# A change to a kernel

A Trainium2 kernel in Tile for eight cores. Each change is traced through the code before it is run; then its result is given, and at the end why.

## The inputs

From the reference program:

~~~python
kernel_name = 'mk_adj_ffn_d1_adj_r2_2548f5'
_drawn_inputs = setup_float32
def setup_float32(seed: int=0):
    np.random.seed(seed)
    _w = jnp.asarray
    def _rec_inputs():
        import jax
        import jax.numpy as jnp
        _gk = jax.random.key(0)
        x = -0.0002928 + 1 * jax.random.normal(jax.random.fold_in(_gk, 1), (8192, 128), jnp.float32)
        _w = (1.0 + jnp.arange(8192, dtype=jnp.float32)) ** (-0.5)
        _w = _w / _w.mean()
        _pij = jnp.clip(0.000488281 * _w[:, None] * _w[None, :], 0.0, 1.0)
        _a = jax.random.uniform(jax.random.fold_in(_gk, 2), (8192, 8192)) < _pij
        _a = jnp.logical_or(_a, jnp.eye(8192, dtype=bool))
        _af = _a.astype(jnp.float32)
        _af = _af * jax.random.uniform(jax.random.fold_in(_gk, 3), (8192, 8192), jnp.float32, 0.05, 6.10351e-05)
        adj = _af
        return (x, adj)
    x, adj = _rec_inputs()
    def _L0_gnn_setup():
        import jax, jax.numpy as jnp
        import numpy as np
        N_NODES = 8192
        D_FEAT = 128
        key = jax.random.key(0)
        k1, k2, k3, k4 = jax.random.split(key, 4)
        X = jax.random.normal(k1, (N_NODES, D_FEAT), dtype=jnp.float32)
        A_hat = jax.random.uniform(k2, (N_NODES, N_NODES), dtype=jnp.float32) / N_NODES
        w = jax.random.uniform(k3, (N_NODES,), dtype=jnp.float32)
        W_agg = jax.random.normal(k4, (D_FEAT, D_FEAT), dtype=jnp.float32) / np.sqrt(D_FEAT)
        return {'X': X, 'A_hat': A_hat, 'w': w, 'W_agg': W_agg}
    _L0_gnn_all = _L0_gnn_setup()
    _L0_gnn_in = {k: v for k, v in _L0_gnn_all.items() if k in ('w', 'W_agg')}
    del _L0_gnn_all
    def _L0_ffn_setup():
        import jax, jax.numpy as jnp
        import numpy as np
        C = 128
        HID = 512
        E = 8
        TEMP = 1.0
        key = jax.random.key(0)
        ks = jax.random.split(key, 7)
        x = jax.random.normal(ks[0], (8, 8192, C), dtype=jnp.float32)
        W1 = jax.random.normal(ks[1], (C, HID), dtype=jnp.float32) * 0.02
        b1 = jnp.zeros((HID,), dtype=jnp.float32)
        Wg = jax.random.normal(ks[2], (HID, E), dtype=jnp.float32) * 0.02
        bg = jnp.zeros((E,), dtype=jnp.float32)
        Wd = jax.random.normal(ks[3], (E, HID, C), dtype=jnp.float32) * 0.02
        bd = jnp.zeros((E, C), dtype=jnp.float32)
        return {'x': x, 'W1': W1, 'b1': b1, 'Wg': Wg, 'bg': bg, 'Wd': Wd, 'bd': bd}
    _L0_ffn_all = _L0_ffn_setup()
    _L0_ffn_in = {k: v for k, v in _L0_ffn_all.items() if k in ('W1', 'b1', 'Wg', 'bg', 'Wd', 'bd')}
    del _L0_ffn_all
    return {'x': x, 'adj': adj, 'L0_gnn_w': _L0_gnn_in['w'], 'L0_gnn_W_agg': _L0_gnn_in['W_agg'], 'L0_ffn_W1': _L0_ffn_in['W1'], 'L0_ffn_b1': _L0_ffn_in['b1'], 'L0_ffn_Wg': _L0_ffn_in['Wg'], 'L0_ffn_bg': _L0_ffn_in['bg'], 'L0_ffn_Wd': _L0_ffn_in['Wd'], 'L0_ffn_bd': _L0_ffn_in['bd']}
def setup_float32(seed=0):
    import zlib
    import numpy as np
    out = dict(_drawn_inputs(seed))
    spreads = {'L0_ffn_b1': (0.0, 0.8), 'L0_ffn_bg': (0.0, 0.594), 'L0_ffn_bd': (0.0, 0.8)}
    factors = {'L0_ffn_W1': 6.929, 'L0_ffn_Wg': 6.729, 'L0_ffn_Wd': 8.0}
    for name, (base, spread) in spreads.items():
        noise = np.random.default_rng([zlib.crc32(name.encode()), seed]).standard_normal(out[name].shape)
        drawn = base * np.exp(spread * noise) if base else spread * noise
        out[name] = jnp.asarray(drawn.astype(out[name].dtype))
    for name, factor in factors.items():
        out[name] = (out[name] * factor).astype(out[name].dtype)
    return out
def setup_inputs():
    return {k: jnp.asarray(v).astype(jnp.bfloat16) for k, v in setup_float32(0).items()}
~~~

## The kernel

This version passes the check below.

~~~python
import heapq
import random
import numpy as np
import concourse.bass as bass
import concourse.tile as tile
from concourse import mybir
from concourse.libnrt import (
    PhysicalAddress,
    get_dma_mask_from_physical,
    logical_to_physical_core_id,
)
F32 = mybir.dt.float32
BF16 = mybir.dt.bfloat16
F16 = mybir.dt.float16
I32 = mybir.dt.int32
U32 = mybir.dt.uint32
ACTF = mybir.ActivationFunctionType
ALU = mybir.AluOpType
AX = mybir.AxisListType
N = 8192
D = 128
HID = 512
E = 8
ROWS = N // 8
NT = ROWS // 128
EPS = 1e-5
GROUPS = [list(range(8))]
MAXR = 256
TRIES = 600
XN_ENG = "AVG"
APOOL, ATPOOL = 6, 5
NS = 8
CHUNKS = [(0, 2, 512), (2, 2, 512), (4, 2, 512), (6, 1, 512), (7, 1, 512)]
LOADS = [(0, 16), "a", (16, 16), "a", (32, 16), "a", (48, 16), "a", "a", "wd"]
class Plan:
    HOP = 0.17
    def __init__(self, free, slots):
        self.ops, self.free, self.slots = [], dict(free), dict(slots)
    def add(self, eng, dur, prio, emit, deps=(), acq=(), rel=(), after=0.0, lat=0.0):
        op = dict(eng=eng, dur=dur, emit=emit, acq=acq, rel=rel, after=after, lat=lat,
                  deps=[d for d in deps if d is not None], at=len(self.ops))
        self.ops.append(op)
        return op
    def simulate(self, prio, limit):
        ops, hop = self.ops, self.HOP
        start, ready = [None] * len(ops), {}
        free, slots, rels = dict(self.free), dict(self.slots), []
        todo = sorted(range(len(ops)), key=lambda i: prio[i])
        now = end = 0.0
        while todo:
            while rels and rels[0][0] <= now + 1e-9:
                slots[heapq.heappop(rels)[1]] += 1
            nxt = rels[0][0] if rels else 1e18
            busy, left = set(), []
            for i in todo:
                op = ops[i]
                eng = op["eng"]
                if eng in busy:
                    left.append(i)
                    continue
                r = ready.get(i)
                if r is None:
                    r = op["after"]
                    for d in op["deps"]:
                        s = start[d["at"]]
                        if s is None:
                            r = None
                            break
                        r = max(r, s + d["dur"] + d["lat"] + (hop if d["eng"] != eng else 0.0))
                    if r is not None:
                        ready[i] = r
                if r is not None:
                    r = max(r, free[eng])
                    if r <= now + 1e-9 and all(slots[p] > 0 for p in op["acq"]):
                        for p in op["acq"]:
                            slots[p] -= 1
                        start[i] = now
                        free[eng] = done = now + op["dur"]
                        end = max(end, done)
                        for p in op["rel"]:
                            heapq.heappush(rels, (done + hop, p))
                            nxt = min(nxt, done + hop)
                        nxt = min(nxt, done)
                        busy.add(eng)
                        continue
                    if r > now + 1e-9:
                        nxt = min(nxt, r)
                if eng == "SP":
                    busy.add(eng)
                left.append(i)
            todo = left
            if todo:
                now = max(nxt, now + 1e-6)
                if now > limit:
                    return 1e9, start
        return end, start
    def run(self, tries):
        ops = self.ops
        tail = [0.0] * len(ops)
        for op in reversed(ops):
            tail[op["at"]] += op["dur"]
            for d in op["deps"]:
                tail[d["at"]] = max(tail[d["at"]], tail[op["at"]] + self.HOP + d["lat"])
        prio = [i - 1e6 if op["eng"] == "SP" else -tail[i] for i, op in enumerate(ops)]
        movable = [i for i, op in enumerate(ops) if op["eng"] != "SP"]
        best, start = self.simulate(prio, 1e6)
        rnd = random.Random(1)
        for _ in range(tries):
            cand = list(prio)
            for i in rnd.sample(movable, rnd.choice((3, 10, 40))):
                cand[i] += rnd.gauss(0, rnd.choice((1, 4, 10)))
            end, s = self.simulate(cand, best)
            if end <= best:
                best, start, prio = end, s, cand
        assert best < 1e6, "the plan cannot run"
        return sorted(ops, key=lambda op: (start[op["at"]], op["at"]))
def input_shard_spec():
    return {
        "adj": (("core_a", "core_b", "hbm"), None),
        "L0_gnn_w": (("core_a", "core_b", "hbm"),),
    }
def kernel(tc, ins, outs):
    nc = tc.nc
    x, adj = ins["x"], ins["adj"]
    out = outs[0]
    ET = mybir.EngineType
    ident_dram = nc.inline_tensor(np.eye(128, dtype=np.float32), name="ident_c")
    iota_dram = nc.inline_tensor(
        np.tile(np.arange(8, dtype=np.float32), (128, 1)), name="iota_c"
    )
    from contextlib import ExitStack
    with ExitStack() as es:
        ep = es.enter_context
        const = ep(tc.sbuf_pool(name="const", bufs=1))
        apool = ep(tc.sbuf_pool(name="apool", bufs=APOOL))
        atpool = ep(tc.sbuf_pool(name="atpool", bufs=ATPOOL))
        wk = ep(tc.sbuf_pool(name="wk", bufs=3))
        sm = ep(tc.sbuf_pool(name="sm", bufs=3))
        zp = ep(tc.sbuf_pool(name="zp", bufs=3))
        ps_y = ep(tc.psum_pool(name="ps_y", bufs=2))
        ps_e = ep(tc.psum_pool(name="ps_e", bufs=2))
        ps_h = ep(tc.psum_pool(name="ps_h", bufs=2))
        ps_m = ep(tc.psum_pool(name="ps_m", bufs=2))
        ep(tc.manual_schedule(engines={ET.PE, ET.Activation, ET.DVE, ET.SP, ET.Pool}))
        pid_a = nc.scalar.partition_id()
        pid_s = nc.sync.partition_id()
        pid_g = nc.gpsimd.partition_id()
        xq = x.rearrange("(q r) d -> q r d", q=4)
        xo = const.tile([128, NS, D], BF16, name="xo")
        for q in range(4):
            eng, pid = ((nc.scalar, pid_a), (nc.sync, pid_s))[q % 2]
            eng.dma_start(
                out=xo[32 * q : 32 * q + 32].rearrange("p (c e) d -> p c (e d)", e=2),
                in_=xq[q, bass.ds(pid * (32 * NS), 32 * NS), :].rearrange(
                    "(c j e) d -> j c (e d)", j=32, e=2
                ),
            )
        ident = const.tile([128, 128], F32, name="ident")
        nc.scalar.dma_start(out=ident[:], in_=ident_dram[:])
        xs = const.tile([128, 64, D], BF16, name="xs")
        def load_xs(t0, n):
            for q in range(4):
                nc.sync.dma_start(
                    out=xs[32 * q : 32 * q + 32, t0 : t0 + n, :].rearrange(
                        "p (c e) d -> p c (e d)", e=2
                    ),
                    in_=xq[q, 32 * t0 : 32 * (t0 + n), :].rearrange(
                        "(c j e) d -> j c (e d)", j=32, e=2
                    ),
                )
        a_tiles = []
        def load_a(ci, f0):
            t0, nt, F = CHUNKS[ci]
            a = apool.tile([128, 4096], BF16, name="a")
            for q in range(4):
                nc.sync.dma_start(
                    out=a[32 * q : 32 * q + 32, 0 : nt * 4 * F].rearrange(
                        "p (g f) -> p g f", f=F
                    ),
                    in_=adj[
                        t0 * 128 : (t0 + nt) * 128,
                        q * 2048 + f0 : q * 2048 + f0 + F,
                    ].rearrange("(i g) f -> i g f", i=32),
                )
            a_tiles.append(a)
        PIECES = [
            (ci, f0) for ci in range(len(CHUNKS)) for f0 in range(0, 2048, CHUNKS[ci][2])
        ]
        xr = const.tile([128, NT, D], BF16, name="xr")
        gw = const.tile([128, NT], BF16, name="gw")
        wagg = const.tile([128, D], BF16, name="wagg")
        w1 = const.tile([128, HID], BF16, name="w1")
        b1 = const.tile([128, 4], BF16, name="b1")
        wg = const.tile([128, 4, E], BF16, name="wg")
        bg1 = const.tile([1, E], BF16, name="bg1")
        ones = const.tile([1, 128], BF16, name="ones")
        b1o = const.tile([1, HID], BF16, name="b1o")
        b1r = const.tile([1, 4, 128], BF16, name="b1r")
        bd = const.tile([E, D], BF16, name="bd")
        wd = const.tile([128, E, 4, D], BF16, name="wd")
        iota8 = const.tile([128, 8], F32, name="iota8")
        mhalf = const.tile([128, 8], F32, name="mhalf")
        nc.gpsimd.memset(mhalf[:], -0.5)
        warm = const.tile([128, 512], BF16, name="warm")
        nc.vector.memset(warm[:], 0.0)
        one = const.tile([128, 1], F32, name="one")
        nc.vector.memset(one[:], 1.0)
        nc.vector.memset(ones[:], 1.0)
        nc.scalar.activation(one[:], one[:], ACTF.Sqrt)
        pool_loads = [
            (xr[:, t0 : t0 + nt, :].rearrange("p t d -> p (t d)"),
             x[bass.ds(pid_g * ROWS + t0 * 128, nt * 128), :].rearrange(
                 "(p t) d -> p (t d)", t=nt))
            for t0, nt, _ in CHUNKS
        ] + [
            (gw[:, t0 : t0 + nt],
             ins["L0_gnn_w"][t0 * 128 : (t0 + nt) * 128].rearrange("(p t) -> p t", t=nt))
            for t0, nt, _ in CHUNKS
        ]
        for o_, i_ in pool_loads:
            nc.gpsimd.dma_start(out=o_, in_=i_)
        def load_weights():
            nc.gpsimd.dma_start(out=wagg[:], in_=ins["L0_gnn_W_agg"][:, :])
            nc.gpsimd.dma_start(out=w1[:], in_=ins["L0_ffn_W1"][:, :])
            nc.gpsimd.dma_start(
                out=b1[:], in_=ins["L0_ffn_b1"][:].rearrange("(p h) -> p h", h=4)
            )
            nc.gpsimd.dma_start(
                out=wg[:], in_=ins["L0_ffn_Wg"][:, :].rearrange("(p h) e -> p h e", h=4)
            )
            nc.gpsimd.dma_start(
                out=bg1[:], in_=ins["L0_ffn_bg"][:].unsqueeze(0)
            )
            nc.gpsimd.dma_start(out=bd[:], in_=ins["L0_ffn_bd"][:, :])
            nc.gpsimd.dma_start(out=b1o[:], in_=ins["L0_ffn_b1"][:].unsqueeze(0))
            nc.gpsimd.dma_start(out=iota8[:], in_=iota_dram[:])
        def rstd(dst, var, n):
            ve = sm.tile([128, 8], F32, name="ve")
            nc.gpsimd.tensor_scalar(ve[:, 0:n], var, EPS, None, ALU.add)
            nc.gpsimd.tensor_tensor(dst, ve[:, 0:n], mhalf[:, 0:n], ALU.pow)
        st_own = const.tile([128, 2 * NS], F32, name="st_own")
        bs_o = const.tile([128, NS, 6], F32, name="bs_o")
        mv_o = const.tile([128, NS, 2], F32, name="mv_o")
        def bn(src, bs, lo, hi):
            for t in range(lo, hi):
                nc.vector.bn_stats(bs[:, t, :], src[:, t, :])
        def aggr(bs, mv, lo, hi):
            for t in range(lo, hi):
                nc.vector.bn_aggr(mv[:, t, :], bs[:, t, :])
        def root(mv, st, lo, hi):
            nc.vector.tensor_scalar(st[:, lo:hi], mv[:, lo:hi, 1], EPS, None, ALU.add)
            nc.scalar.activation(st[:, lo:hi], st[:, lo:hi], ACTF.Sqrt)
        def finish(mv, st, n, lo, hi):
            nc.vector.reciprocal(st[:, lo:hi], st[:, lo:hi])
            nc.vector.scalar_tensor_tensor(
                st[:, n + lo : n + hi], mv[:, lo:hi, 0], -1.0, st[:, lo:hi],
                ALU.mult, ALU.mult,
            )
        bn(xo, bs_o, 0, NS)
        aggr(bs_o, mv_o, 0, NS)
        root(mv_o, st_own, 0, NS)
        finish(mv_o, st_own, NS, 0, NS)
        pst = ps_m.tile([128, 128], F32, name="pst", tag="m")
        nc.tensor.transpose(pst[0 : 2 * NS, :], st_own[:], ident[:])
        st_snd = const.tile([2 * NS, 128], F32, name="st_snd")
        nc.vector.tensor_copy(st_snd[:], pst[0 : 2 * NS, :])
        identb = const.tile([128, 128], F16, name="identb")
        at_tiles = {}
        def transpose_a(i, part, parts):
            ci, f0 = PIECES[i]
            t0, nt, F = CHUNKS[ci]
            n = nt * 4 * F
            if part == 0:
                at_tiles[i] = atpool.tile([128, 4096], BF16, name="at")
            c = F // 64 // parts
            src = a_tiles[i][:, 0:n].bitcast(I32).rearrange(
                "p (b c i) -> p b c i", b=nt * 4, c=F // 64
            )
            dst = at_tiles[i][:, 0:n].bitcast(I32).rearrange(
                "p (c b i) -> p b c i", c=F // 64, b=nt * 4
            )
            cs = slice(part * c, part * c + c)
            nc.vector.transpose(dst[:, :, cs, :], src[:, :, cs, :])
        pw = ps_y.tile([128, 512], F32, name="pw", tag="py")
        for i in range(12):
            nc.tensor.matmul(pw[:], warm[:, 0:128], warm[:], start=True, stop=True)
        xn = const.tile([128, 64, D], F16, name="xn")
        st_all = const.tile([128, 8, 2 * NS], F32, name="st_all")
        def normalise(t):
            r, k = t // NS, t % NS
            rr, nb = st_all[:, r, k : k + 1], st_all[:, r, NS + k : NS + k + 1]
            if XN_ENG[t % len(XN_ENG)] == "A":
                nc.scalar.activation(
                    xn[:, t, :], xs[:, t, :], ACTF.Identity, bias=nb, scale=rr
                )
            else:
                eng = nc.gpsimd if XN_ENG[t % len(XN_ENG)] == "G" else nc.vector
                eng.tensor_scalar(
                    xn[:, t, :], xs[:, t, :], rr, nb, ALU.mult, ALU.add
                )
        st_rcv = const.tile([2 * NS, 8, 128], F32, name="st_rcv")
        with tc.collective(replica_groups=GROUPS, shared_outs=[st_rcv[:]], sems=1) as cc:
            (rs,) = cc.sems
            inc = cc.remote_dma_broadcast_einops(
                st_rcv[:], st_snd[:], remote_sem=rs, repeat="R p f -> S p R f"
            )
            cc.wait_inc(rs, inc, acquire=[st_rcv[:]])
        load_weights()
        nc.scalar.activation(identb[:], ident[:], ACTF.Copy)
        w1p = const.tile([128, 4, 128], BF16, name="w1p")
        b1f = const.tile([128, 4], F32, name="b1f")
        st_r = const.tile([128, 16], F32, name="st_r")
        th = const.tile([128, NT], F32, name="th")
        sg = const.tile([128, NT], F32, name="sg")
        oms = const.tile([128, NT], F32, name="oms")
        al = const.tile([128, NT], F32, name="al")
        be = const.tile([128, NT], F32, name="be")
        base = const.tile([128, NT, D], F32, name="base")
        osb = const.tile([128, NT, D], BF16, name="osb")
        plan = Plan(
            dict(SP=4.4, V=9.0, A=9.0, P=12.0, G=13.0),
            dict(a=APOOL, at=ATPOOL, py=2, ph=2, pe=2, m=2, z=3),
        )
        add = plan.add
        piece_ld, xs_ld = [], {}
        def add_xs(t0, n, prio):
            op = add("SP", n * 0.0993, prio, lambda: load_xs(t0, n), lat=2.0, after=2.5)
            for t in range(t0, t0 + n):
                xs_ld[t] = op
        def add_piece(i):
            ci, f0 = PIECES[i]
            _, nt, F = CHUNKS[ci]
            piece_ld.append(
                add("SP", max(2.25, nt * F * 0.0031), 0, lambda: load_a(ci, f0),
                    acq=["a"], lat=2.0)
            )
        for what in LOADS:
            if what == "wd":
                wd_ld = add(
                    "SP", 3.2, 0,
                    lambda: nc.sync.dma_start(
                        out=wd[:],
                        in_=ins["L0_ffn_Wd"][:, :, :].rearrange(
                            "e (p h) d -> p e h d", h=4
                        ),
                    ),
                    lat=2.0,
                )
            elif what == "a":
                add_piece(len(piece_ld))
            else:
                add_xs(*what, 0)
        while len(piece_ld) < len(PIECES):
            add_piece(len(piece_ld))
        def gather_pe():
            pst2 = ps_m.tile([128, 8, 2 * NS], F32, name="pst2", tag="m")
            for r in range(8):
                nc.tensor.transpose(
                    pst2[:, r, :], st_rcv[:, r, :], ident[0 : 2 * NS, 0 : 2 * NS]
                )
            hold["pst2"] = pst2
        hold = {}
        g1 = add("P", 0.5, -3, gather_pe, acq=["m"], after=15.0)
        g2 = add(
            "V", 0.2, -3, lambda: nc.vector.tensor_copy(st_all[:], hold["pst2"][:]),
            [g1], rel=["m"],
        )
        xn_op = {}
        for t in range(64):
            xn_op[t] = add(
                XN_ENG[t % len(XN_ENG)],
                dict(A=0.387, G=0.421, V=0.25)[XN_ENG[t % len(XN_ENG)]], -2,
                lambda t=t: normalise(t),
                [xs_ld[t], g2], after=10.6,
            )
        bs_r = const.tile([128, NT, 6], F32, name="bs_r")
        mv_r = const.tile([128, NT, 2], F32, name="mv_r")
        pr = [
            add("V", 0.404, 0.5 + j / 8, lambda j=j: bn(xr, bs_r, 2 * j, 2 * j + 2))
            for j in range(4)
        ]
        pr.append(add("V", 0.85, 0.9, lambda: (
            aggr(bs_r, mv_r, 0, NT),
            nc.vector.tensor_scalar(st_r[:, 0:8], mv_r[:, :, 1], EPS, None, ALU.add),
        ), pr))
        pr_a = add("A", 0.1, -2, lambda: nc.scalar.activation(
            st_r[:, 0:8], st_r[:, 0:8], ACTF.Sqrt), [pr[-1]])
        pr_v = add("V", 0.3, 0.5, lambda: finish(mv_r, st_r, 8, 0, 8), [pr_a])
        pr_t = add("A", 1.4, 0.4, lambda: nc.scalar.activation(
            th[:], gw[:], ACTF.Tanh, scale=0.5), [pr_a] + [xn_op[t] for t in range(60, 64)])
        def coeffs():
            nc.gpsimd.tensor_scalar(sg[:], th[:], 0.5, 0.5, ALU.mult, ALU.add)
            nc.gpsimd.tensor_scalar(oms[:], th[:], -0.5, 0.5, ALU.mult, ALU.add)
            nc.gpsimd.tensor_mul(al[:], oms[:], st_r[:, 0:8])
            nc.gpsimd.tensor_scalar(al[:], al[:], 1.0, None, ALU.add)
            nc.gpsimd.tensor_mul(be[:], oms[:], st_r[:, 8:16])
        pr_c = add("G", 1.2, 0.4, coeffs, [pr_t, pr_v])
        def base_t(t):
            nc.gpsimd.tensor_scalar(
                base[:, t, :], xr[:, t, :], al[:, t : t + 1], be[:, t : t + 1],
                ALU.mult, ALU.add,
            )
        base_op = [
            add("G", 0.43, 0.45 + t * 0.5, lambda t=t: base_t(t), [pr_c])
            for t in range(NT)
        ]
        def weights_pool():
            nc.gpsimd.tensor_copy(w1p[:], w1[:].rearrange("c (p h) -> c h p", h=4))
            nc.gpsimd.tensor_copy(b1f[:], b1[:])
            nc.gpsimd.tensor_copy(b1r[:], b1o[:].rearrange("o (p h) -> o h p", h=4))
        w_op = add("G", 1.3, 0.3, weights_pool, [xn_op[t] for t in range(60, 64)])
        def add_ffn(ci, py, last, prev2):
            t0, nt, F = CHUNKS[ci]
            R = nt * 128
            pr0 = 100 * ci + 50
            st = {}
            tail = ci == len(CHUNKS) - 1
            def yt_():
                yt = wk.tile([128, MAXR], BF16, name="yt")
                nc.scalar.activation(
                    yt[:, 0:R].rearrange("p (t i b) -> p b t i", t=nt, b=4),
                    py["t"][:, 0:R].rearrange("p (b t i) -> p b t i", t=nt, b=4),
                    ACTF.Copy,
                )
                st["yt"] = yt
            o_yt = add("A", 0.05 + 0.107 * nt, pr0, yt_, [last, prev2], rel=["py"])
            def agg_():
                st["pa"] = pa = ps_m.tile([128, MAXR], F32, name="pa", tag="m")
                for k in range(nt):
                    sl = slice(128 * k, 128 * k + 128)
                    nc.tensor.matmul(
                        pa[:, sl], st["yt"][:, sl], wagg[:], start=True, stop=True
                    )
            o_agg = add("P", 0.13 * nt, pr0, agg_, [o_yt], acq=["m"])
            def relu_():
                st["t1"] = t1 = wk.tile([128, MAXR], F32, name="t1")
                for k in range(nt):
                    sl = slice(128 * k, 128 * k + 128)
                    nc.scalar.activation(
                        t1[:, sl], st["pa"][:, sl], ACTF.Relu,
                        scale=sg[:, t0 + k : t0 + k + 1],
                    )
            o_relu = add("A", 0.251 * nt, pr0, relu_, [o_agg, pr_c], rel=["m"])
            def x1_():
                st["x1"] = x1 = wk.tile([128, MAXR], F32, name="x1")
                nc.vector.tensor_add(
                    x1[:, 0:R], st["t1"][:, 0:R],
                    base[:, t0 : t0 + nt, :].rearrange("p t d -> p (t d)"),
                )
                bs = sm.tile([128, 2, 6], F32, name="bs")
                st["mv"] = mv = sm.tile([128, 2, 2], F32, name="mv")
                for k in range(nt):
                    nc.vector.bn_stats(bs[:, k, :], x1[:, 128 * k : 128 * k + 128])
                for k in range(nt):
                    nc.vector.bn_aggr(mv[:, k, :], bs[:, k, :])
            o_x1 = add("V", 0.32 + 0.41 * nt, pr0, x1_,
                       [o_relu] + base_op[t0 : t0 + nt])
            def pow_():
                st["r2"] = r2 = sm.tile([128, 4], F32, name="r2")
                rstd(r2[:, 0:nt], st["mv"][:, 0:nt, 1], nt)
            o_pow = add("G", 0.63 + 0.16 * nt, pr0 - 60, pow_, [o_x1])
            def xn2_():
                st["xn2"] = xn2 = wk.tile([128, MAXR], F16, name="xn2")
                for k in range(nt):
                    sl = slice(128 * k, 128 * k + 128)
                    (nc.vector if tail else nc.gpsimd).tensor_scalar(
                        xn2[:, sl], st["x1"][:, sl], st["mv"][:, k, 0:1],
                        st["r2"][:, k : k + 1], ALU.subtract, ALU.mult,
                    )
            if tail:
                o_xn2 = add("V", 0.256 * nt, pr0, xn2_, [o_pow])
            else:
                o_xn2 = add("G", 0.421 * nt, pr0 - 60, xn2_, [o_pow])
            def tr_():
                st["pt"] = pt = ps_m.tile([128, MAXR], F16, name="pt", tag="m")
                for k in range(nt):
                    sl = slice(128 * k, 128 * k + 128)
                    nc.tensor.transpose(pt[:, sl], st["xn2"][:, sl], identb[:])
            o_tr = add("P", 0.13 * nt, pr0, tr_, [o_xn2], acq=["m"])
            def xT_():
                st["xT"] = xT = wk.tile([128, MAXR], F16, name="xT")
                nc.scalar.activation(xT[:, 0:R], st["pt"][:, 0:R], ACTF.Copy)
            o_xT = add("A", 0.05 + 0.107 * nt, pr0, xT_, [o_tr], rel=["m"])
            g = 512 // R
            gelus = []
            for h0 in range(0, 4, g):
                def w1_(h0=h0):
                    st["ph", h0] = ph = ps_h.tile([128, 512], F32, name="ph")
                    for j in range(g):
                        if tail:
                            nc.tensor.matmul(
                                ph[:, R * j : R * j + R],
                                b1r[:, h0 + j, :], ones[:], start=True, stop=False,
                            )
                        nc.tensor.matmul(
                            ph[:, R * j : R * j + R], w1p[:, h0 + j, :],
                            st["xT"][:, 0:R], start=not tail, stop=True,
                        )
                def gelu_(h0=h0):
                    if "hs" not in st:
                        st["hs"] = wk.tile([128, 4, MAXR], F16, name="hs")
                    if tail:
                        assert g == 4
                        nc.scalar.activation(
                            st["hs"][:, :, 0:R],
                            st["ph", h0][:].rearrange("p (h n) -> p h n", h=4),
                            ACTF.Gelu,
                        )
                        return
                    for j in range(g):
                        nc.scalar.activation(
                            st["hs"][:, h0 + j, 0:R],
                            st["ph", h0][:, R * j : R * j + R], ACTF.Gelu,
                            bias=b1f[:, h0 + j : h0 + j + 1],
                        )
                o_w1 = add("P", 0.5 if tail else 0.3, pr0, w1_, [o_xT, w_op], acq=["ph"])
                gelus.append(
                    add("A", 0.5 if tail else g * (0.144 + 0.107 * nt), pr0, gelu_, [o_w1], rel=["ph"])
                )
            def gate_():
                st["pg"] = pg = ps_m.tile([128, 2, E], F32, name="pg", tag="m")
                for k in range(nt):
                    nc.tensor.matmul(
                        pg[:, k, :], ones[:], bg1[:], start=True, stop=False
                    )
                    for h in range(4):
                        nc.tensor.matmul(
                            pg[:, k, :], st["hs"][:, h, 128 * k : 128 * k + 128],
                            wg[:, h, :], start=False, stop=h == 3,
                        )
            o_gate = add("P", 0.3 * nt, pr0, gate_, gelus, acq=["m"])
            def max_():
                st["mx"] = mx = sm.tile([128, 2, 8], F32, name="mx")
                st["ix"] = ix = sm.tile([128, 2, 8], U32, name="ix")
                for k in range(nt):
                    nc.vector.max(mx[:, k, :], st["pg"][:, k, :])
                for k in range(nt):
                    nc.vector.max_index(ix[:, k, :], mx[:, k, :], st["pg"][:, k, :])
            o_max = add("V", 0.13 + 0.18 * nt, pr0, max_, [o_gate])
            def onehot_(eng):
                ixf = sm.tile([128, 2, 1], F32, name="ixf")
                eng.tensor_copy(ixf[:, 0:nt], st["ix"][:, 0:nt, 0:1])
                st["oh"] = oh = sm.tile([128, 2, E], F32, name="oh")
                for k in range(nt):
                    eng.tensor_scalar(
                        oh[:, k, :], iota8[:], ixf[:, k, :], None, ALU.is_equal
                    )
            if tail:
                o_oh = add("V", 0.3, pr0, lambda: onehot_(nc.vector), [o_max])
            else:
                o_oh = add("G", 0.3 + 0.19 * nt, pr0, lambda: onehot_(nc.gpsimd), [o_max])
            def nmx_():
                st["nmx"] = nmx = sm.tile([128, 2, 1], F32, name="nmx")
                nc.gpsimd.tensor_scalar(
                    nmx[:, 0:nt], st["mx"][:, 0:nt, 0:1], -0.5, None, ALU.mult
                )
            o_nmx = add("G", 0.2, pr0, nmx_, [o_max])
            def tanh_():
                st["et"] = et = sm.tile([128, 2, E], F32, name="et")
                for k in range(nt):
                    nc.scalar.activation(
                        et[:, k, :], st["pg"][:, k, :], ACTF.Tanh,
                        bias=st["nmx"][:, k, :], scale=0.5,
                    )
            o_tanh = add("A", 0.16 * nt, pr0, tanh_, [o_nmx], rel=["m"])
            def dn_():
                st["dn"] = dn = sm.tile([128, 2, E], F32, name="dn")
                nc.gpsimd.tensor_scalar(
                    dn[:, 0:nt], st["et"][:, 0:nt], -1.0, 1.0, ALU.mult, ALU.add
                )
            o_dn = add("G", 0.2, pr0, dn_, [o_tanh])
            def sum_exp_():
                dn = st["dn"]
                nc.vector.reciprocal(dn[:, 0:nt], dn[:, 0:nt])
                ex = sm.tile([128, 2, E], F32, name="ex")
                st["p"] = sme = sm.tile([128, 2, 1], F32, name="sme")
                for k in range(nt):
                    nc.vector.scalar_tensor_tensor(
                        ex[:, k], st["et"][:, k], 1.0, dn[:, k],
                        ALU.add, ALU.mult, accum_out=sme[:, k],
                    )
                nc.vector.reciprocal(sme[:, 0:nt], sme[:, 0:nt])
            o_p = add("V", 0.52 + 0.09 * nt, pr0, sum_exp_, [o_dn])
            def mb_():
                st["mb"] = mb = sm.tile([128, 2, E], F16, name="mb")
                nc.gpsimd.tensor_copy(mb[:, 0:nt], st["oh"][:, 0:nt])
            o_mb = add("G", 0.2, pr0, mb_, [o_oh])
            def pm_():
                st["pm"] = pm = ps_m.tile([128, MAXR], F16, name="pm", tag="m")
                for k in range(nt):
                    nc.tensor.transpose(
                        pm[0:E, 128 * k : 128 * k + 128], st["mb"][:, k, :], identb[:]
                    )
            o_pm = add("P", 0.13 * nt, pr0, pm_, [o_mb], acq=["m"])
            def mT_():
                st["mT"] = mT = sm.tile([E, MAXR], F16, name="mT")
                nc.scalar.activation(mT[:, 0:R], st["pm"][0:E, 0:R], ACTF.Copy)
            o_mT = add("A", 0.05 + 0.107 * nt, pr0, mT_, [o_pm], rel=["m"])
            def pb_():
                st["pb"] = pb = ps_m.tile([128, MAXR], F32, name="pb", tag="m")
                for k in range(nt):
                    sl = slice(128 * k, 128 * k + 128)
                    nc.tensor.matmul(
                        pb[:, sl], st["mT"][:, sl], bd[:], start=True, stop=True
                    )
            o_pb = add("P", 0.13 * nt, pr0, pb_, [o_mT], acq=["m"])
            if tail:
                def x1b_():
                    st["x1b"] = x1b = wk.tile([128, MAXR], F32, name="x1b")
                    for k in range(nt):
                        sl = slice(128 * k, 128 * k + 128)
                        nc.vector.scalar_tensor_tensor(
                            x1b[:, sl], st["pb"][:, sl], st["p"][:, k],
                            st["x1"][:, sl], ALU.mult, ALU.add,
                        )
                o_x1b = add("V", 0.28 * nt, pr0, x1b_, [o_pb, o_p], rel=["m"])
            else:
                def pbs_():
                    st["pbs"] = pbs = wk.tile([128, MAXR], F32, name="pbs")
                    nc.scalar.activation(pbs[:, 0:R], st["pb"][:, 0:R], ACTF.Copy)
                o_x1b = add("A", 0.05 + 0.107 * nt, pr0, pbs_, [o_pb], rel=["m"])
            for k in range(nt):
                def down_(k, half, h):
                    if h == 0:
                        st["pe", k, half] = ps_e.tile([128, 4, D], F32, name="pe")
                    nc.tensor.matmul(
                        st["pe", k, half][:], st["hs"][:, h, 128 * k : 128 * k + 128],
                        wd[:, 4 * half : 4 * half + 4, h, :],
                        start=h == 0, stop=h == 3,
                    )
                def evac_(k, eng, e):
                    if e == 0:
                        st["z", k] = zp.tile([128, E, D], BF16, name="z")
                    src = st["pe", k, e // 4][:, e % 4, :]
                    m = st["oh"][:, k, e : e + 1]
                    if eng == "A":
                        nc.scalar.activation(
                            st["z", k][:, e, :], src, ACTF.Copy, scale=m
                        )
                    else:
                        nc.vector.tensor_scalar(
                            st["z", k][:, e, :], src, m, None, ALU.mult
                        )
                def zadd(eng, k, dst, src, n):
                    z = st["z", k]
                    eng.tensor_add(
                        z[:, dst : dst + n, :], z[:, dst : dst + n, :],
                        z[:, src : src + n, :],
                    )
                ev = {}
                for half in range(2):
                    d = None
                    for h in range(4):
                        d = add(
                            "P", 0.268, pr0,
                            lambda k=k, half=half, h=h: down_(k, half, h),
                            [d] if h else gelus + [wd_ld], acq=["pe"] if h == 0 else [],
                        )
                    for e in range(4 * half, 4 * half + 4):
                        eng = "V" if tail and e >= 6 else "A"
                        ev[e] = add(
                            eng, 0.255 if eng == "A" else 0.27, pr0,
                            lambda k=k, eng=eng, e=e: evac_(k, eng, e),
                            [d, o_oh] + ([ev[0]] if e else [])
                            + ([ev[x] for x in range(4 * half, e)] if e % 4 == 3 else []),
                            acq=["z"] if e == 0 else [], rel=["pe"] if e % 4 == 3 else [],
                        )
                e0, e1, e2 = ev[3], ev[5], ev[7]
                if tail:
                    s0 = add("V", 0.21, pr0, lambda k=k: zadd(nc.vector, k, 0, 2, 2), [e0])
                    def sum_(k=k):
                        zadd(nc.vector, k, 4, 6, 2)
                        zadd(nc.vector, k, 0, 4, 2)
                        zadd(nc.vector, k, 0, 1, 1)
                        nc.vector.scalar_tensor_tensor(
                            osb[:, t0 + k, :], st["z", k][:, 0, :], st["p"][:, k],
                            st["x1b"][:, 128 * k : 128 * k + 128], ALU.mult, ALU.add,
                        )
                    o_sum = add("V", 1.3, pr0, sum_, [s0, ev[4], e1, e2, o_x1b], rel=["z"])
                else:
                    def sum_(k=k):
                        zadd(nc.vector, k, 0, 4, 4)
                        zadd(nc.vector, k, 0, 2, 2)
                    def sum2_(k=k):
                        sl = slice(128 * k, 128 * k + 128)
                        z, pbs = st["z", k], st["pbs"]
                        nc.gpsimd.tensor_add(z[:, 0, :], z[:, 0, :], z[:, 1, :])
                        nc.gpsimd.tensor_add(pbs[:, sl], pbs[:, sl], z[:, 0, :])
                        nc.gpsimd.tensor_scalar(
                            pbs[:, sl], pbs[:, sl], st["p"][:, k], None, ALU.mult
                        )
                        nc.gpsimd.tensor_add(
                            osb[:, t0 + k, :], pbs[:, sl], st["x1"][:, sl]
                        )
                    o_sum = add("V", 0.67, pr0, sum_, [e0, e2])
                    o_sum = add("G", 1.75, pr0, sum2_, [o_sum, o_x1b, o_p], rel=["z"])
            return o_sum
        i_piece = 0
        done = [None, None, None]
        for ci, (t0, nt, F) in enumerate(CHUNKS):
            R = nt * 128
            py = {}
            last = None
            for f0 in range(0, 2048, F):
                i = i_piece
                parts = max(1, nt * F // 512)
                n8 = F // 256
                tr = []
                for part in range(parts):
                    tr.append(
                        add("V", 0.07 + nt * F * 2 / parts / 960, 100 * ci + i,
                            lambda i=i, part=part, parts=parts: transpose_a(i, part, parts),
                            [piece_ld[i]] + tr[-1:],
                            acq=["at"] if part == 0 else [],
                            rel=["a"] if part == parts - 1 else [])
                    )
                for u in range(n8):
                    def mm(i=i, u=u, f0=f0, F=F, R=R, py=py):
                        if f0 == 0 and u == 0:
                            py["t"] = ps_y.tile([128, 512], F32, name="py")
                        atv = at_tiles[i][:, 0 : R // 32 * F].rearrange(
                            "p (c n e) -> p c e n", c=F // 64, e=2
                        )
                        for w in range(u * 8, u * 8 + 8):
                            t = f0 // 32 + w
                            nc.tensor.matmul(
                                py["t"][:, 0:R], xn[:, t, :], atv[:, w // 2, w % 2, :],
                                start=t == 0, stop=t == 63,
                            )
                    tt = range(f0 // 32 + u * 8, f0 // 32 + u * 8 + 8)
                    last = add(
                        "P", 8 * (R * 0.000513 + 0.002), 100 * ci + i, mm,
                        [last, tr[(u + 1) * parts // n8 - 1]] + [xn_op[t] for t in tt],
                        acq=["py"] if f0 == 0 and u == 0 else [],
                        rel=["at"] if u == n8 - 1 else [],
                    )
                i_piece += 1
            done.append(add_ffn(ci, py, last, done[-3]))
        for op in plan.run(TRIES):
            op["emit"]()
        land = const.tile([128, 8, NT, D], BF16, name="land")
        SENDS = [(0, 4), (4, 2), (6, 1), (7, 1)]
        with tc.collective(
            replica_groups=GROUPS, shared_outs=[land[:]], sems=len(SENDS)
        ) as cc:
            for arm in tc.SwitchCoreId([ET.Pool]):
                lg_ = arm.logical
                rank = lg_ % 8
                phys = [
                    logical_to_physical_core_id(
                        lg_ - rank + r, arm.node_id_4 & 1, trn_type="TRN2"
                    )
                    for r in range(8)
                ]
                masks = [get_dma_mask_from_physical(phys[r], phys[0]) for r in range(8)]
                total = sum(m.bit_count() for m in masks[1:])
                outv = out.rearrange("(r n) d -> r n d", r=8)
                def store(t0, nt, lo, hi, src):
                    nc.gpsimd.dma_start(
                        out=outv[lo:hi, t0 * 128 : (t0 + nt) * 128, :].rearrange(
                            "r (p t) d -> p r (t d)", t=nt
                        ),
                        in_=src.rearrange("p r t d -> p r (t d)"),
                    )
                if rank == 0:
                    cc.wait_entry_barrier(synchronizes=[land[:]])
                    for (s0, sn), ls in zip(SENDS, cc.sems):
                        mine = [c for c in CHUNKS if s0 <= c[0] < s0 + sn]
                        for t0, nt, _ in mine:
                            store(t0, nt, 0, 1, osb[:, t0 : t0 + nt, :].unsqueeze(1))
                        cc.wait_inc(ls, total, acquire=[land[:, :, s0 : s0 + sn, :]])
                        for t0, nt, _ in mine:
                            store(t0, nt, 1, 8, land[:, 1:8, t0 : t0 + nt, :])
                else:
                    pa0 = PhysicalAddress.from_phys(phys[0])
                    for (s0, sn), ls in zip(SENDS, cc.sems):
                        cc.remote_dma(
                            land[:, rank, s0 : s0 + sn, :],
                            osb[:, s0 : s0 + sn, :],
                            remote_sem=ls,
                            pid=pa0.pnc,
                            routing_id=pa0.rid,
                            dma_engine_mask=masks[rank],
                        )
~~~

## The check

Each version is built for the chip and then run in the instruction-level simulator with its race detector on. The run must end, and the outputs must be finite and agree with the reference within bounds. A version can fail by a data race, a semaphore race, a deadlock, NaN or inf, wrong values, a read of memory that it has not written, or a refusal by the build. The simulator fills memory that was never written with NaN and refuses most reads of bytes that still belong to an earlier tile. Tile gives a tile its slot at its first write; tiles of one tag take their slots in the order in which the code first writes them, while other ready work may be reordered; a deadlock over slots is found when the kernel is built. The race detector takes semaphore waits and drains, with what follows from them, as order. Queue order serves between TensorE's matmuls and transposes, except in the row-tile case below; on another engine it does not order a compute instruction's write after an earlier compute instruction's read, whatever the distance. It also counts as data races, when nothing orders them, two engines on one PSUM bank and 32-partition quadrant, reads included; two matmuls from different row tiles of one tiling mode into one bank and quadrant; and two Pool instructions in which different Q7 cores both read or both write the same 16 partitions, the cores being counted from each operand's start partition. A wait on an engine's compute instruction covers its earlier compute instructions. Most reads of SBUF or PSUM bytes last written under another tensor's name are refused, padding included.

## Change 1, to the kernel above

~~~diff
--- before.py
+++ after.py
@@ -26,6 +26,8 @@
 EPS = 1e-5
 GROUPS = [list(range(8))]
 MAXR = 256
+SPLIT = 2
+TAILS = 2
 TRIES = 600
 XN_ENG = "AVG"
 APOOL, ATPOOL = 6, 5
@@ -113,7 +115,9 @@
             if end <= best:
                 best, start, prio = end, s, cand
         assert best < 1e6, "the plan cannot run"
-        return sorted(ops, key=lambda op: (start[op["at"]], op["at"]))
+        for op in ops:
+            op["start"] = start[op["at"]]
+        return sorted(ops, key=lambda op: (op["start"], op["at"]))
 def input_shard_spec():
     return {
         "adj": (("core_a", "core_b", "hbm"), None),
@@ -317,6 +321,64 @@
         be = const.tile([128, NT], F32, name="be")
         base = const.tile([128, NT, D], F32, name="base")
         osb = const.tile([128, NT, D], BF16, name="osb")
+        land = const.tile([128, 8, NT, D], BF16, name="land")
+        outv = out.rearrange("(r n) d -> r n d", r=8)
+        def store_own(ci):
+            t0, nt, _ = CHUNKS[ci]
+            nc.sync.dma_start(
+                out=out[t0 * 128 : (t0 + nt) * 128, :].rearrange(
+                    "(p t) d -> p (t d)", t=nt
+                ),
+                in_=osb[:, t0 : t0 + nt, :].rearrange("p t d -> p (t d)"),
+            )
+        def to_rank0(lo, hi):
+            groups = [CHUNKS[lo:hi]] if hi < len(CHUNKS) else [[c] for c in CHUNKS[lo:hi]]
+            first = CHUNKS[lo][0]
+            end = CHUNKS[hi - 1][0] + CHUNKS[hi - 1][1]
+            area = land[:, :, first:end, :]
+            with tc.collective(
+                replica_groups=GROUPS, shared_outs=[area], sems=len(groups),
+                stream=f"g{lo}",
+            ) as cc:
+                for arm in tc.SwitchCoreId([ET.Pool, ET.SP]):
+                    lg_ = arm.logical
+                    rank = lg_ % 8
+                    phys = [
+                        logical_to_physical_core_id(
+                            lg_ - rank + r, arm.node_id_4 & 1, trn_type="TRN2"
+                        )
+                        for r in range(8)
+                    ]
+                    masks = [
+                        get_dma_mask_from_physical(phys[r], phys[0]) for r in range(8)
+                    ]
+                    total = sum(m.bit_count() for m in masks[1:])
+                    if rank == 0:
+                        cc.wait_entry_barrier(synchronizes=[area])
+                    for group, ls in zip(groups, cc.sems):
+                        s0 = group[0][0]
+                        s1 = group[-1][0] + group[-1][1]
+                        if rank == 0:
+                            cc.wait_inc(ls, total, acquire=[land[:, :, s0:s1, :]])
+                            for t0, nt, _ in group:
+                                nc.sync.dma_start(
+                                    out=outv[
+                                        1:8, t0 * 128 : (t0 + nt) * 128, :
+                                    ].rearrange("r (p t) d -> p r (t d)", t=nt),
+                                    in_=land[:, 1:8, t0 : t0 + nt, :].rearrange(
+                                        "p r t d -> p r (t d)"
+                                    ),
+                                )
+                        else:
+                            pa0 = PhysicalAddress.from_phys(phys[0])
+                            cc.remote_dma(
+                                land[:, rank, s0:s1, :],
+                                osb[:, s0:s1, :],
+                                remote_sem=ls,
+                                pid=pa0.pnc,
+                                routing_id=pa0.rid,
+                                dma_engine_mask=masks[rank],
+                            )
         plan = Plan(
             dict(SP=4.4, V=9.0, A=9.0, P=12.0, G=13.0),
             dict(a=APOOL, at=ATPOOL, py=2, ph=2, pe=2, m=2, z=3),
@@ -414,7 +476,7 @@
             R = nt * 128
             pr0 = 100 * ci + 50
             st = {}
-            tail = ci == len(CHUNKS) - 1
+            tail = ci >= len(CHUNKS) - TAILS
             def yt_():
                 yt = wk.tile([128, MAXR], BF16, name="yt")
                 nc.scalar.activation(
@@ -423,7 +485,7 @@
                     ACTF.Copy,
                 )
                 st["yt"] = yt
-            o_yt = add("A", 0.05 + 0.107 * nt, pr0, yt_, [last, prev2], rel=["py"])
+            o_yt = add("A", 0.05 + 0.107 * nt, pr0, yt_, [last] + prev2, rel=["py"])
             def agg_():
                 st["pa"] = pa = ps_m.tile([128, MAXR], F32, name="pa", tag="m")
                 for k in range(nt):
@@ -500,7 +562,6 @@
                     if "hs" not in st:
                         st["hs"] = wk.tile([128, 4, MAXR], F16, name="hs")
                     if tail:
-                        assert g == 4
                         nc.scalar.activation(
                             st["hs"][:, :, 0:R],
                             st["ph", h0][:].rearrange("p (h n) -> p h n", h=4),
@@ -619,6 +680,7 @@
                     st["pbs"] = pbs = wk.tile([128, MAXR], F32, name="pbs")
                     nc.scalar.activation(pbs[:, 0:R], st["pb"][:, 0:R], ACTF.Copy)
                 o_x1b = add("A", 0.05 + 0.107 * nt, pr0, pbs_, [o_pb], rel=["m"])
+            sums = []
             for k in range(nt):
                 def down_(k, half, h):
                     if h == 0:
@@ -694,9 +756,10 @@
                         )
                     o_sum = add("V", 0.67, pr0, sum_, [e0, e2])
                     o_sum = add("G", 1.75, pr0, sum2_, [o_sum, o_x1b, o_p], rel=["z"])
-            return o_sum
+                sums.append(o_sum)
+            return sums
         i_piece = 0
-        done = [None, None, None]
+        done = [[], [], []]
         for ci, (t0, nt, F) in enumerate(CHUNKS):
             R = nt * 128
             py = {}
@@ -736,49 +799,10 @@
                     )
                 i_piece += 1
             done.append(add_ffn(ci, py, last, done[-3]))
+            add("SP", 0.6, 0, lambda ci=ci: store_own(ci), [piece_ld[-1]] + done[-1])
+            if ci == SPLIT - 1:
+                send_after = sum(done, [])
+        add("G", 1.5, 0, lambda: to_rank0(0, SPLIT), send_after + [piece_ld[-1]])
         for op in plan.run(TRIES):
             op["emit"]()
-        land = const.tile([128, 8, NT, D], BF16, name="land")
-        SENDS = [(0, 4), (4, 2), (6, 1), (7, 1)]
-        with tc.collective(
-            replica_groups=GROUPS, shared_outs=[land[:]], sems=len(SENDS)
-        ) as cc:
-            for arm in tc.SwitchCoreId([ET.Pool]):
-                lg_ = arm.logical
-                rank = lg_ % 8
-                phys = [
-                    logical_to_physical_core_id(
-                        lg_ - rank + r, arm.node_id_4 & 1, trn_type="TRN2"
-                    )
-                    for r in range(8)
-                ]
-                masks = [get_dma_mask_from_physical(phys[r], phys[0]) for r in range(8)]
-                total = sum(m.bit_count() for m in masks[1:])
-                outv = out.rearrange("(r n) d -> r n d", r=8)
-                def store(t0, nt, lo, hi, src):
-                    nc.gpsimd.dma_start(
-                        out=outv[lo:hi, t0 * 128 : (t0 + nt) * 128, :].rearrange(
-                            "r (p t) d -> p r (t d)", t=nt
-                        ),
-                        in_=src.rearrange("p r t d -> p r (t d)"),
-                    )
-                if rank == 0:
-                    cc.wait_entry_barrier(synchronizes=[land[:]])
-                    for (s0, sn), ls in zip(SENDS, cc.sems):
-                        mine = [c for c in CHUNKS if s0 <= c[0] < s0 + sn]
-                        for t0, nt, _ in mine:
-                            store(t0, nt, 0, 1, osb[:, t0 : t0 + nt, :].unsqueeze(1))
-                        cc.wait_inc(ls, total, acquire=[land[:, :, s0 : s0 + sn, :]])
-                        for t0, nt, _ in mine:
-                            store(t0, nt, 1, 8, land[:, 1:8, t0 : t0 + nt, :])
-                else:
-                    pa0 = PhysicalAddress.from_phys(phys[0])
-                    for (s0, sn), ls in zip(SENDS, cc.sems):
-                        cc.remote_dma(
-                            land[:, rank, s0 : s0 + sn, :],
-                            osb[:, s0 : s0 + sn, :],
-                            remote_sem=ls,
-                            pid=pa0.pnc,
-                            routing_id=pa0.rid,
-                            dma_engine_mask=masks[rank],
-                        )
+        to_rank0(SPLIT, len(CHUNKS))
~~~

### Trace

1. Hunks in order.
 - Constants `SPLIT = 2` and `TAILS = 2` are added.
 - `Plan.run` stores `op["start"]`; the sort key is unchanged.
 - `land` moves ahead of the plan, with the same shape and pool. `store_own` (SP, `osb` to `out`) and `to_rank0(lo, hi)` (a collective with `stream=f"g{lo}"`, Pool and SP arms) are new.
 - `tail` becomes `ci >= len(CHUNKS) - TAILS`, so it holds for chunks 3 and 4.
 - `prev2` becomes a list; `assert g == 4` goes.
 - `add_ffn` returns `sums`, a list.
 - The loop adds one SP op per chunk, and a G op for the early send is added after it. The closing collective becomes `to_rank0(2, 5)`.

2. The list plumbing. `done = [[], [], []]`. At ci=0, `done[-3]` is `[]`, so the deps are `[last] + []`. At ci=3, `done` holds three empties and d0, d1, d2, and `done[-3]` is d0. At ci=4 it is d1. The `wk` pool has 3 buffers, so chunk 3 reuses chunk 0's slots after both of d0's sums; the old code named only the k=1 sum. `Plan.add` filters None by element, and every element is an op. The types close.

3. `send_after`. At ci=1, `ci == SPLIT - 1` is true after `done.append`, so `sum(done, [])` is the two sums of chunk 0 and the two of chunk 1. `to_rank0(0, 2)` reads `osb[:, 0:4, :]`. Those bytes are written by `sum2_` at t0+k = 0, 1, 2, 3. The dependency puts all four earlier in the emission, so Tile sees the writes first and can add the waits. The same holds for `store_own(ci)` with `done[-1]`: for chunk 2, both sums, t=4 and 5. The late bound `ci` is fixed by `lambda ci=ci`.

4. Can the plan still run? SP ops carry priority `i - 1e6`, and `if op["eng"] == "SP": busy.add(eng)` keeps them in list order. The loads were all added before any `store_own`, since `piece_ld` is filled to `len(PIECES)` first. A waiting store therefore blocks only later stores. `store_own` acquires no slot. The plan ends.

5. Does chunk 3 as a tail have right shapes? (6, 1, 512): nt=1, R=128, g=512//128=4, so h0 takes only 0. The removed assertion would hold. `ph` is [128, 512] F32, 2 KiB, one bank. For j=0..3, the bias matmul from `b1r[:, j, :]` (K=1, M=128) with `ones` [1,128] starts the group, then `w1p` ends it, before j+1 starts. Each new `start` clears the bank's bits, but the preceding columns are finished and are only read. The PSUM page makes this safe: bits are cleared, not data. `b1r` is written in `weights_pool`, and `o_w1` depends on `w_op`. The Gelu reads the bank as (h n) into `hs[:, :, 0:128]`; no bias is needed, since PE added it.

6. The tail's other half for chunk 3. `x1b` is [128, 256] F32 in `wk`; it now has two uses against three slots. `o_x1b` reads `pb`, `p` and `x1`, deps `[o_pb, o_p]`, and releases `m`; `x1` is written before through `o_pow` and the chain to `o_max`. `xn2_` runs on DVE with one SBUF tensor and [128,1] scalars, all legal. `onehot_(nc.vector)` reads `ix`, `iota8`. `mb_` stays on Pool and depends on `o_oh`. In `sum_`, `s0` adds z[2:4] into z[0:2] after ev[3], which waits for ev[0..2]; then z[6:8] into z[4:6] after ev[4], ev[5], ev[7]; ev[7] waits for ev[6]. Then (0,4,2), then (0,1,1): all eight experts are summed. The factor `p` is the reciprocal of the summed exponentials, applied to z and to pb alike, as in `sum2_`. Values agree.

7. Banks in that tail: is ACT on e=4, 5 able to meet DVE on e=6, 7 in one `pe` bank? ev[6] depends only on d, `o_oh` and ev[0], so the plan may overlap them. Tile, though, serialises two engines on one bank within a tensor, and both read the same tile `st["pe", k, 1]`. No conflict. The slot count: `pe` is released at e=3 and e=7, and each depends on the rest of its half.

8. `to_rank0(0, 2)`: hi=2 < 5, so one group [(0,2,512),(2,2,512)], first=0, end=4, one semaphore. Peers send `osb[:, 0:4]` to `land[:, rank, 0:4]`. Rank 0 waits `total`, then stores t0=0 and t0=2 from `land[:, 1:8, ...]`. `to_rank0(2, 5)`: hi=5, groups t 4:6, 6:7, 7:8, three semaphores. Each peer sends once per group, with `masks[rank]`, and `total` sums the masks of ranks 1 to 7. The counts match in each group. Areas 0:4 and 4:8 are disjoint and cover `land`; column 0 is never read now, so its unwritten bytes do no harm.

9. Output coverage on rank 0: `store_own` writes rows 0–1023 in pieces 0:256, 256:512, 512:768, 768:896, 896:1024; the collectives write r=1..7. The row maps `(p t) d` equal the removed `store` and the load of `xr`. No overlap, so no DRAM race. Other cores now write rows 0–1023 of their own `out` too. The removed code sent everything to rank 0 by remote DMA, which indicates a private `out` per core; how `out` is placed is not printed.

10. Is the store legal on SP? The DMA page ties casts to GpSimd. `osb` and `land` are BF16 and the inputs are cast to bfloat16; the dtype of `out` is not printed, though bf16 is the natural reading. Destination [128, 7, 256] has 128 outermost, so k=16, with 8×7 runs per engine, far below 65,535.

11. Could the mid-plan collective hang? On rank 0, Pool or SP stands in `wait_inc` for peers' chunks 0 and 1. Peers compute these without anything from rank 0 beyond the completed statistics broadcast and rank 0's entry into the collective. Rank 0's entry depends only on its own earlier emissions. SP then holds only later stores; all loads precede it because of `piece_ld[-1]`. Every edge points back in emission order, and the two collectives come in the same order on all cores, since `to_rank0(0, SPLIT)` is an op of the plan and `to_rank0(SPLIT, len(CHUNKS))` is emitted after it. No cycle.

12. Could increments of the two collectives mix? In this kernel the two collectives have their own `cc.sems`, and the streams are `g0` and `g2`, distinct from the first broadcast's. A fast peer may enter g2 while rank 0 is still in g0; its sends go to other bytes and another semaphore. How the entry barrier of a stream is built is not printed.

13. The address of `land` must be equal across cores. All cores build one program and `const` has one buffer per name, so it is. The total space does not grow.

14. Weighing: no fault follows from the printed lines. The riskiest new access is rank 0's SP read of `land[:, 1:8, 0:4]` in the middle of the plan, closed by `cc.wait_inc(ls, total, acquire=[land[:, :, s0:s1, :]])`. Residual doubt lies in the builder's handling of a mid-plan switch and of the stream barriers, which could show as a hang or a semaphore race. The forecast is a pass.

Verdict before the run: it passes the check (chance of passing: 75 in 100).

### Result

The version passed the check.

## Why change 1 passed

A near version read memory that it had not written, or went out of bounds:

~~~text
concourse.bass_interp.WorkerFailure: Worker process crashed during simulation: 2 (exit code 1), 3 (exit code 1), 4 (exit code 1), 5 (exit code 1), 6 (exit code 1), 7 (exit code 1), 8 (exit code 1)
Worker 2 raised RuntimeError: Attempt to read data for sbuf tensor osb_238 (id: 42) accessed memory that's partially uninitialized
(The other workers' errors are in this exception's `raised`, and on stderr.)
~~~

From that version to this one:

~~~diff
--- before.py
+++ after.py
@@ -338,5 +338,6 @@
             area = land[:, :, first:end, :]
             with tc.collective(
-                replica_groups=GROUPS, shared_outs=[area], sems=len(groups)
+                replica_groups=GROUPS, shared_outs=[area], sems=len(groups),
+                stream=f"g{lo}",
             ) as cc:
                 for arm in tc.SwitchCoreId([ET.Pool, ET.SP]):
@@ -485,5 +486,5 @@
                 )
                 st["yt"] = yt
-            o_yt = add("A", 0.05 + 0.107 * nt, pr0, yt_, [last, prev2], rel=["py"])
+            o_yt = add("A", 0.05 + 0.107 * nt, pr0, yt_, [last] + prev2, rel=["py"])
             def agg_():
                 st["pa"] = pa = ps_m.tile([128, MAXR], F32, name="pa", tag="m")
@@ -680,4 +681,5 @@
                     nc.scalar.activation(pbs[:, 0:R], st["pb"][:, 0:R], ACTF.Copy)
                 o_x1b = add("A", 0.05 + 0.107 * nt, pr0, pbs_, [o_pb], rel=["m"])
+            sums = []
             for k in range(nt):
                 def down_(k, half, h):
@@ -755,7 +757,8 @@
                     o_sum = add("V", 0.67, pr0, sum_, [e0, e2])
                     o_sum = add("G", 1.75, pr0, sum2_, [o_sum, o_x1b, o_p], rel=["z"])
-            return o_sum
+                sums.append(o_sum)
+            return sums
         i_piece = 0
-        done = [None, None, None]
+        done = [[], [], []]
         for ci, (t0, nt, F) in enumerate(CHUNKS):
             R = nt * 128
@@ -797,7 +800,7 @@
                 i_piece += 1
             done.append(add_ffn(ci, py, last, done[-3]))
-            add("SP", 0.6, 0, lambda ci=ci: store_own(ci), [piece_ld[-1]] + done[-1:])
+            add("SP", 0.6, 0, lambda ci=ci: store_own(ci), [piece_ld[-1]] + done[-1])
             if ci == SPLIT - 1:
-                send_after = list(done[3:])
+                send_after = sum(done, [])
         add("G", 1.5, 0, lambda: to_rank0(0, SPLIT), send_after + [piece_ld[-1]])
         for op in plan.run(TRIES):
~~~

The place most easily broken is the set of `osb` reads now inside the plan. The plan emits ops in its own searched order, which keeps to the listed deps, the slots and the engines but does not know which bytes an op reads or writes. Tile orders a read behind writes already emitted, so a read emitted before its writer finds nothing to wait for.

`to_rank0(0, SPLIT)` sends `osb[:, 0:4, :]`, which four `sum2_` ops fill, two for each of chunks 0 and 1. Here `sums.append(o_sum)` with `return sums`, and then `send_after = sum(done, [])`, list all four. `done[-1]` does the same for `store_own`.

In the near version `return o_sum` gave only the k=1 sum, and `list(done[3:])` held two of the four. A k=0 sum shares the G queue, but the plan may place it after the k=1 sum and after the send. The message fits: `osb_238` is "partially uninitialized".

Workers 2 to 8 are listed as crashed and 1 is not. That points, likely, to `cc.remote_dma`, which only ranks other than 0 issue; the message does not name the instruction. `store_own` had the same gap through `done[-1:]`. The earlier kernel had the single return too, but its send was emitted after the whole plan.

The deciding rule comes from the code (the emission order) and the check's statement on unwritten reads.

The trace in hindsight. The forecast was right. Step 3 decided it: it counted "the two sums of chunk 0 and the two of chunk 1" and matched them to t = 0 to 3.

Step 11 is false in "Pool or SP stands in `wait_inc`": by default `cc.wait_inc` executes nothing and holds no engine; the later SP stores that read `land` wait for the count. The conclusion of no hang stands.

Step 14 ranks the `land` read as riskiest; the near run shows the `osb` read was the fragile one.

Steps 9, 10 and 12 left the placement of `out`, its dtype and the entry barriers open, as not printed. The pass shows only that none of them failed in the simulator; no run on the chip is shown.

To carry over. When a send or store is moved into a plan that reorders emission, check that its deps list the writer of every slice it reads, not just the last one that a helper returns.
